# Ordering of Pool placement copies against full-width Pool instructions in the fused convolution and windowed-attention kernel

A Trainium2 kernel in raw Bass, reviewed for correctness before it was run.

## The reference

~~~python
import numpy as np
import jax
import jax.numpy as jnp
def _softmax(x, axis=-1):
    return jax.nn.softmax(x, axis=axis)
def _gelu(x):
    return jax.nn.gelu(x, approximate=True)
def _silu(x):
    return jax.nn.silu(x)
def _sigmoid(x):
    return jax.nn.sigmoid(x)
def _layernorm(x, axis=-1, eps=1e-5):
    m = jnp.mean(x, axis=axis, keepdims=True)
    v = jnp.var(x, axis=axis, keepdims=True)
    return (x - m) / jnp.sqrt(v + eps)
def _scatter_add(tgt, idx, src, axis=0):
    return tgt.at[idx].add(src)
def _segment_sum(src, seg, n):
    return jax.ops.segment_sum(src, seg, n)
kernel_name = 'mk_conv_preact_d2_conv_nchw256_49dd4a'
def setup_inputs(seed: int = 0):
    np.random.seed(seed)
    _w = jnp.asarray
    def _rec_inputs():
        import jax
        import jax.numpy as jnp
        _gk = jax.random.key(seed)
        x = -0.0002023 + 1 * jax.random.normal(jax.random.fold_in(_gk, 1), (8, 256, 56, 56), jnp.float32)
        return x
    x = _rec_inputs()
    def _L0_conv_setup():
        import jax, jax.numpy as jnp
        import numpy as np
        KH, KW = (3, 3)
        PAD = 1
        STRIDE = 1
        IN_CH, OUT_CH = (256, 256)
        SPARSITY = 0.9
        key = jax.random.key(seed)
        kx, kw, km = jax.random.split(key, 3)
        x = jax.random.normal(kx, (8, IN_CH, 56, 56), dtype=jnp.float32)
        in_feats = IN_CH * KH * KW
        w_dense = jax.random.normal(kw, (OUT_CH, in_feats), dtype=jnp.float32) * 0.05
        mask = (jax.random.uniform(km, (OUT_CH, in_feats)) > SPARSITY).astype(jnp.float32)
        weight = w_dense * mask
        return {'x': x, 'weight': weight}
    _L0_conv_all = _L0_conv_setup()
    _L0_conv_in = {k: v for k, v in _L0_conv_all.items() if k in ('weight', )}
    del _L0_conv_all
    def _L1_conv_setup():
        import jax, jax.numpy as jnp
        from jax import lax
        import numpy as np
        WS = 4
        DIM = 8
        HEADS = 32
        TOT = 256
        CIN = 256
        COUT = 256
        NS = 1
        BN_EPS = 1e-05
        def _avg_pool5(x):
            s = lax.reduce_window(x, 0.0, lax.add, (1, 1, 5, 5), (1, 1, 1, 1), [(0, 0), (0, 0), (2, 2), (2, 2)])
            return s / 25.0
        key = jax.random.key(seed)
        k0, k1, k2 = jax.random.split(key, 3)
        B, H, W = (4, 192, 192)
        x = jax.random.normal(k0, (B, CIN, H, W), jnp.float32)
        qkv_w = jax.random.normal(k1, (3 * TOT, CIN), jnp.float32) * 0.02
        proj_w = jax.random.normal(k2, (COUT, TOT * (1 + NS)), jnp.float32) * 0.02
        bn_gamma = jnp.ones((COUT,), jnp.float32)
        bn_beta = jnp.zeros((COUT,), jnp.float32)
        bn_mean = jnp.zeros((COUT,), jnp.float32)
        bn_var = jnp.ones((COUT,), jnp.float32)
        return {'x': x, 'qkv_w': qkv_w, 'proj_w': proj_w, 'bn_gamma': bn_gamma, 'bn_beta': bn_beta, 'bn_mean': bn_mean, 'bn_var': bn_var}
    _L1_conv_all = _L1_conv_setup()
    _L1_conv_in = {k: v for k, v in _L1_conv_all.items() if k in ('qkv_w', 'proj_w', 'bn_gamma', 'bn_beta', 'bn_mean', 'bn_var', )}
    del _L1_conv_all
    return {
        "x": x,
        "L0_conv_weight": _L0_conv_in["weight"],
        "L1_conv_qkv_w": _L1_conv_in["qkv_w"],
        "L1_conv_proj_w": _L1_conv_in["proj_w"],
        "L1_conv_bn_gamma": _L1_conv_in["bn_gamma"],
        "L1_conv_bn_beta": _L1_conv_in["bn_beta"],
        "L1_conv_bn_mean": _L1_conv_in["bn_mean"],
        "L1_conv_bn_var": _L1_conv_in["bn_var"],
    }
def reference(x, L0_conv_weight, L1_conv_qkv_w, L1_conv_proj_w, L1_conv_bn_gamma, L1_conv_bn_beta, L1_conv_bn_mean, L1_conv_bn_var):
    import jax
    import jax.numpy as jnp
    def _L0_conv_ref(x, weight):
        import jax, jax.numpy as jnp
        import numpy as np
        KH, KW = (3, 3)
        PAD = 1
        STRIDE = 1
        IN_CH, OUT_CH = (256, 256)
        SPARSITY = 0.9
        patches = jax.lax.conv_general_dilated_patches(x, filter_shape=(KH, KW), window_strides=(STRIDE, STRIDE), padding=((PAD, PAD), (PAD, PAD)))
        B, F, Ho, Wo = patches.shape
        out = jnp.einsum('of,bfp->bop', weight, patches.reshape(B, F, Ho * Wo))
        return out.reshape(B, weight.shape[0], Ho, Wo)
    def _L1_conv_ref(x, qkv_w, proj_w, bn_gamma, bn_beta, bn_mean, bn_var):
        import jax, jax.numpy as jnp
        from jax import lax
        import numpy as np
        WS = 4
        DIM = 8
        HEADS = 32
        TOT = 256
        CIN = 256
        COUT = 256
        NS = 1
        BN_EPS = 1e-05
        def _avg_pool5(x):
            s = lax.reduce_window(x, 0.0, lax.add, (1, 1, 5, 5), (1, 1, 1, 1), [(0, 0), (0, 0), (2, 2), (2, 2)])
            return s / 25.0
        B, C, H, W = x.shape
        ws = WS
        Hn, Wn = (H // ws, W // ws)
        xw = x.reshape(B, C, Hn, ws, Wn, ws).transpose(0, 2, 4, 1, 3, 5)
        xw = xw.reshape(-1, C, ws, ws)
        N = xw.shape[0]
        qkv = jnp.einsum('nchw,oc->nohw', xw, qkv_w)
        pooled = _avg_pool5(qkv)
        msq = jnp.concatenate([qkv, pooled], axis=1)
        msq = msq.reshape(N, -1, 3 * DIM, ws * ws).transpose(0, 1, 3, 2)
        q = jax.nn.relu(msq[..., :DIM])
        k = jax.nn.relu(msq[..., DIM:2 * DIM])
        v = msq[..., 2 * DIM:]
        v = jnp.pad(v, ((0, 0), (0, 0), (0, 0), (0, 1)), constant_values=1.0)
        kv = jnp.einsum('ngld,nglm->ngdm', k, v)
        out = jnp.einsum('ngld,ngdm->nglm', q, kv)
        out = out[..., :-1] / (out[..., -1:] + 1e-15)
        out = out.transpose(0, 1, 3, 2).reshape(N, -1, ws, ws)
        Cw = out.shape[1]
        out = out.reshape(B, Hn, Wn, Cw, ws, ws).transpose(0, 3, 1, 4, 2, 5)
        out = out.reshape(B, Cw, H, W)
        y = jnp.einsum('nchw,oc->nohw', out, proj_w)
        inv = bn_gamma / jnp.sqrt(bn_var + BN_EPS)
        y = y * inv[None, :, None, None] + (bn_beta - bn_mean * inv)[None, :, None, None]
        return y
    def _gn(v, G=32, eps=1e-5):
        B_, C_, H_, W_ = v.shape
        g = v.reshape(B_, G, C_ // G, H_, W_)
        m = jnp.mean(g, axis=(2, 3, 4), keepdims=True)
        s = jnp.var(g, axis=(2, 3, 4), keepdims=True)
        return ((g - m) / jnp.sqrt(s + eps)).reshape(v.shape)
    def _ln_c(v, eps=1e-6):
        m = jnp.mean(v, axis=1, keepdims=True)
        s = jnp.var(v, axis=1, keepdims=True)
        return (v - m) / jnp.sqrt(s + eps)
    def _ln_t(v, eps=1e-5):
        m = jnp.mean(v, axis=-1, keepdims=True)
        s = jnp.var(v, axis=-1, keepdims=True)
        return (v - m) / jnp.sqrt(s + eps)
    def _to_tokens(v):
        B_, C_, H_, W_ = v.shape
        return v.reshape(B_, C_, H_ * W_).transpose(0, 2, 1)
    def _from_tokens(t, like):
        B_, C_, H_, W_ = like.shape
        return t.transpose(0, 2, 1).reshape(B_, C_, H_, W_)
    x = x + _L0_conv_ref(_gn(x), L0_conv_weight)
    x = x + _L1_conv_ref(_gn(x), L1_conv_qkv_w, L1_conv_proj_w, L1_conv_bn_gamma, L1_conv_bn_beta, L1_conv_bn_mean, L1_conv_bn_var)
    return x
_drawn_inputs = setup_inputs
def setup_inputs(seed=0):
    import zlib
    import numpy as np
    out = dict(_drawn_inputs(seed))
    spreads = {'L1_conv_bn_gamma': (1.0, 0.6),
     'L1_conv_bn_beta': (0.0, 0.1),
     'L1_conv_bn_mean': (0.0, 0.1),
     'L1_conv_bn_var': (1.0, 0.6)}
    factors = {}
    for name, (base, spread) in spreads.items():
        noise = np.random.default_rng([zlib.crc32(name.encode()), seed]).standard_normal(out[name].shape)
        drawn = base * np.exp(spread * noise) if base else spread * noise
        out[name] = jnp.asarray(drawn.astype(out[name].dtype))
    for name, factor in factors.items():
        out[name] = (out[name] * factor).astype(out[name].dtype)
    return out
~~~

## The kernel before

This version failed with a data race:

~~~text
RaceCondition: Serialization hazard (Pool instruction with Q7 core 0 reading SBUF partitions 32-47 then Pool instruction with Q7 core 2 reading SBUF partitions 32-47): the earlier instruction is Pool instruction #23 and engine Pool is only synchronized with Pool instructions through #21 when the current instruction issues; two Q7 cores both reading, or both writing, the same 16 SBUF partitions at the same time can corrupt data and hang the Pool engine (seen on trn2 hardware). Make the Pool engine wait for the earlier instruction's completion before it issues the current one.
Earlier instruction:
I-6921 :  PL TensorScalarPtr wait:S[att_done]>=R[Pool_tmp_6910] out=[dt.float32@kvb_set+131076:[[4032, 32], [144, 14], [1, 36]]] in=[dt.float32@kvm_set+37440:[[1152, 32], [288, 2], [1, 252]], 1, 0] op0=AluOpType.mult reverse0=False op1=AluOpType.add reverse1=False apply_transpose=False is_tensor_scalar_addr=False is_scalar_tensor_tensor=False is_tensor_tensor_scan=False negate_second_output=False  update:S[placed_pool]++1
Current instruction:
I-6935 :  PL TensorTensor wait:S[qraw_ready]>=R[Pool_tmp_6932] out=[dt.float32@qm_set:[[112, 128], [1, 112]]] in=[dt.float32@qraw_set+1:[[448, 128], [4, 112]], dt.float32@qraw_set+2:[[448, 128], [4, 112]]] op=AluOpType.add  update:S[q_step]++1
~~~

~~~python
import numpy as np
import concourse.bass as bass
from concourse import mybir
from contextlib import ExitStack
F32 = mybir.dt.float32
ALU = mybir.AluOpType
ACT = mybir.ActivationFunctionType
B, C, H, W = 8, 256, 56, 56
P = 128
KT = C // P
MT = C // P
HW = H * W
TAPS = 9
PADW = W + 2
WS = 4
TOK = WS * WS
WIN_PER_ROW = W // WS
ROWS = H // WS
ROW_TOK = WIN_PER_ROW * TOK
NWIN = WIN_PER_ROW // 2
TT = NWIN * TOK
TILES = 2 * ROWS
CHUNK_H = 2 * WS
CHUNKS = H // CHUNK_H
CHUNK = CHUNK_H * W
DIM = 8
G = 2 * C // P
HEADS_G = P // DIM
QUADS = P // 32
HEADS_Q = 32 // DIM
KVW = QUADS * HEADS_Q * (DIM + 1)
QW = HEADS_Q * (DIM + 1)
SLOTS = NWIN + 1
GN_GROUP = C // 32
GN_EPS = 1e-5
BN_EPS = 1e-5
DEN_EPS = 1e-15
POOL_SCALE = 1.0 / 25.0
BATCHES = ((0, 3), (3, 2), (5, 2))
T_A = 4
DMA = 16
BANK_Q = 0
BANK_TA = 1
BANK_KV = 2
BANK_S = (3, 4)
BANK_TB = 3
BANK_O = (5, 6, 7)
BANK_C = (5, 6)
PLACE = {"act": ((0, 0), (1, 0), (0, 1)), "pool": ((0, 2), (1, 1), (0, 3), (1, 2)), "dve": ((1, 3),)}
def build(nc, x, w_conv, w_q, w_kv, w_proj, bn, gavg, pool_m, ident, hmask, vinit, out):
    ctx = ExitStack()
    with ctx:
        def sb(name, shape):
            return ctx.enter_context(nc.sbuf_tensor(name, shape, F32))
        def sem(name):
            return ctx.enter_context(nc.semaphore(name))
        wc = sb("wc", [P, KT, TAPS, C])
        wq = sb("wq", [P, KT, C])
        wkv = sb("wkv", [P, KT, 2 * C])
        wp = sb("wp", [P, G, C])
        bnp = sb("bnp", [P, 4, MT])
        gav = sb("gav", [P, P])
        poolm = sb("poolm", [TT, TT])
        idn = sb("idn", [P, P])
        hm = sb("hm", [P, HEADS_Q])
        xs = sb("xs", [P, 2, KT, HW])
        xp = sb("xp", [P, KT, H + 2, PADW])
        st0 = sb("st0", [P, KT, CHUNKS, 6])
        st1 = sb("st1", [P, KT, CHUNKS, 6])
        mv = sb("mv", [P, KT, 2])
        dev = sb("dev", [P, 8, KT])
        gn0 = sb("gn0", [P, 2, KT])
        gn1 = sb("gn1", [P, 2, KT])
        bni = sb("bni", [P, MT])
        bns = sb("bns", [P, MT])
        bnt = sb("bnt", [P, 6, MT])
        xh = sb("xh", [P, 2, KT, ROW_TOK])
        qs = sb("qs", [P, G, 2, ROW_TOK + TOK])
        qraw = sb("qraw", [P, MT * ROW_TOK])
        qh = sb("qh", [P, MT * ROW_TOK])
        qm = sb("qm", [P, MT * ROW_TOK // 4])
        qsum = sb("qsum", [P, MT * ROW_TOK])
        raw = sb("raw", [TT, 2, 2 * C])
        kr = sb("kr", [TT, 2, 2 * C])
        vp = sb("vp", [TT, C])
        ve = sb("ve", [TT, 2, SLOTS, C])
        kvm = sb("kvm", [P, 2, 2, SLOTS, QW])
        kvb = sb("kvb", [P, G, NWIN, KVW])
        den = sb("den", [P, NWIN, HEADS_G])
        rcp = sb("rcp", [P, NWIN, HEADS_G])
        ao = sb("ao", [P, NWIN, P])
        at = sb("at", [P, G, 2, ROW_TOK])
        yb = sb("yb", [P, MT, ROW_TOK])
        ps = ctx.enter_context(nc.psum_tensor("ps", [P, 8, 512], F32))
        x_loaded = sem("x_loaded")
        w_loaded = sem("w_loaded")
        c_loaded = sem("c_loaded")
        ve_loaded = [sem("ve0_loaded"), sem("ve1_loaded")]
        stored = sem("stored")
        conv_done = sem("conv_done")
        gsum_done = sem("gsum_done")
        kv_done = sem("kv_done")
        pool_done = sem("pool_done")
        q_done = sem("q_done")
        ktv_done = sem("ktv_done")
        att_done = sem("att_done")
        tr_done = sem("tr_done")
        proj_done = sem("proj_done")
        raw_ready = sem("raw_ready")
        kp_ready = sem("kp_ready")
        vp_ready = sem("vp_ready")
        placed = {e: sem("placed_" + e) for e in PLACE}
        q_ready = sem("q_ready")
        qraw_ready = sem("qraw_ready")
        at_ready = sem("at_ready")
        y_ready = sem("y_ready")
        root_ready = sem("root_ready")
        set_up = sem("set_up")
        conv_added = sem("conv_added")
        gn_in = sem("gn_in")
        gn_step = sem("gn_step")
        gn_var = sem("gn_var")
        xp_ready = sem("xp_ready")
        st0_done = sem("st0_done")
        st1_done = sem("st1_done")
        bn_ready = sem("bn_ready")
        bn_step = sem("bn_step")
        xh_ready = sem("xh_ready")
        k_ready = sem("k_ready")
        masked = sem("masked")
        den_ready = sem("den_ready")
        rcp_ready = sem("rcp_ready")
        ao_ready = sem("ao_ready")
        qp_ready = sem("qp_ready")
        pad_ready = sem("pad_ready")
        q_step = sem("q_step")
        qsum_ready = sem("qsum_ready")
        out_ready = sem("out_ready")
        block = ctx.enter_context(nc.Block())
        N_ACT, N_POOL, N_DVE = (len(PLACE[e]) for e in ("act", "pool", "dve"))
        def slots(eng, b, slot, last):
            slot(b * TILES - 1, b * ROWS, -1, b, 0, last)
            for t in range(4):
                slot(b * TILES + t, b * ROWS, t, b, 0, last)
            with eng.Fori(1, CHUNKS - 1) as c:
                for t in range(4):
                    slot(b * TILES + c * 4 + t, b * ROWS + c * 2, 4 + t, b, c, last)
            for i in range(TILES - 4, TILES + 2):
                slot(b * TILES + i, b * ROWS + (i // 4) * 2, i, b, i // 4, last)
        def grow(R0, i, r):
            return R0 + (r - (2 * (i // 4) if i >= 0 else 0))
        def lrow(c, i, r):
            return c * 2 + (r - (2 * (i // 4) if i >= 0 else 0))
        def xs_row(par, mt, row, n=ROW_TOK):
            return xs[:, bass.ds(par, 1), mt, bass.ds(row * ROW_TOK, n)]
        def alone(eng, value):
            value = value if isinstance(value, int) else eng.to_reg(value)
            eng.wait_ge(c_loaded, DMA)
            return value
        @block.sync
        def _(sp):
            def load_x(img):
                for kt in range(KT):
                    sp.dma_start(xs[:, bass.ds(img % 2, 1), kt, :],
                                 x[bass.ds(img, 1), kt * P:(kt + 1) * P, :].rearrange("o p n -> p o n")).then_inc(x_loaded, DMA)
            load_x(0)
            for dst, src in ((gav, gavg), (bnp, bn)):
                sp.dma_start(dst[:], src).then_inc(c_loaded, DMA)
            for kt in range(KT):
                sp.dma_start(wc[:, kt], w_conv[:, kt]).then_inc(w_loaded, DMA)
            for dst, src in ((wq, w_q), (wkv, w_kv), (wp, w_proj), (poolm, pool_m), (idn, ident), (hm, hmask)):
                sp.dma_start(dst[:], src).then_inc(c_loaded, DMA)
            for h in range(2):
                sp.dma_start(ve[:, h], vinit).then_inc(c_loaded, DMA)
            sp.wait_ge(c_loaded, 10 * DMA)
            sp.wait_ge(x_loaded, KT * DMA)
            load_x(1)
            def slot(T, R0, i, b, c, last):
                if i + 1 < TILES:
                    par = (i + 1) % 2
                    sp.wait_ge(raw_ready, alone(sp, T + 2))
                    if i >= 0:
                        sp.wait_ge(ktv_done, alone(sp, 2 * T + 1))
                    for w in range(NWIN):
                        sp.dma_start(ve[w * TOK:(w + 1) * TOK, 0, w, :],
                                     raw[w * TOK:(w + 1) * TOK, par, C:2 * C]).then_inc(ve_loaded[0], DMA)
                    sp.wait_ge(vp_ready, alone(sp, T + 2))
                    if i >= 0:
                        sp.wait_ge(ktv_done, alone(sp, 2 * T + 2))
                    for w in range(NWIN):
                        sp.dma_start(ve[w * TOK:(w + 1) * TOK, 1, w, :],
                                     vp[w * TOK:(w + 1) * TOK, :]).then_inc(ve_loaded[1], DMA)
                if i % 2 == 1 and 0 <= (i - 3) // 2 < ROWS:
                    r = (i - 3) // 2
                    sp.wait_ge(out_ready, alone(sp, grow(R0, i, r) + 1))
                    row = lrow(c, i, r)
                    for mt in range(MT):
                        sp.dma_start(out[bass.ds(b, 1), mt * P:(mt + 1) * P, bass.ds(row * ROW_TOK, ROW_TOK)]
                                     .rearrange("o p n -> p o n"),
                                     xs_row(b % 2, mt, row)).then_inc(stored, DMA)
            with sp.Fori(0, B - 2) as b:
                slots(sp, b, slot, False)
                sp.wait_ge(stored, alone(sp, (b + 1) * (MT * ROWS * DMA)))
                load_x(b + 2)
            with sp.Fori(B - 2, B) as b:
                slots(sp, b, slot, False)
            sp.wait_ge(stored, B * MT * ROWS * DMA)
        @block.tensor
        def _(pe):
            def conv(img):
                pe.wait_ge(xp_ready, alone(pe, img + 1))
                with pe.Fori(0, CHUNKS) as c:
                    for mt in range(MT):
                        n = (img * CHUNKS + c) * MT + mt
                        pe.wait_ge(conv_added, n + 1)
                        k = 0
                        for kt in range(KT):
                            for tap in range(TAPS):
                                dy, dx = tap // 3, tap % 3
                                last = nc.tensor.matmul(
                                    ps[:, BANK_C[mt], 0:CHUNK], wc[:, kt, tap, mt * P:(mt + 1) * P],
                                    xp[:, kt, bass.ds(c * CHUNK_H + dy, CHUNK_H), dx:dx + W],
                                    start=(k == 0), stop=(k == KT * TAPS - 1))
                                k += 1
                        last.then_inc(conv_done, 1)
            def group_sums(n):
                for s in range(2):
                    pe.wait_ge(gn_in, 2 * n + s + 1)
                    src = mv[:, :, 0] if s == 0 else dev[:, 1, :]
                    nc.tensor.matmul(ps[:, BANK_Q, s * KT:(s + 1) * KT], gav[:], src,
                                     start=True, stop=True).then_inc(gsum_done, 1)
            def slot(T, R0, i, b, c, last_image):
                par1, par = (i + 1) % 2, i % 2
                if i + 1 < TILES:
                    rp = ((i + 1) // 2) % 2
                    if i % 2 == 1:
                        pe.wait_ge(xh_ready, grow(R0, i, (i + 1) // 2) + 1)
                    if i >= 0:
                        pe.wait_ge(vp_ready, T + 1)
                    off = ((i + 1) % 2) * TT
                    for kt in range(KT):
                        last = nc.tensor.matmul(ps[0:TT, BANK_KV, :], xh[:, rp, kt, off:off + TT],
                                                wkv[:, kt, :], start=(kt == 0), stop=(kt == KT - 1))
                    last.then_inc(kv_done, 1)
                if 1 <= i <= TILES:
                    j = i - 1
                    rp, off = (j // 2) % 2, (j % 2) * TT
                    pe.wait_ge(placed["act"], N_ACT * T)
                    pe.wait_ge(placed["pool"], N_POOL * T)
                    pe.wait_ge(placed["dve"], N_DVE * T)
                    pe.wait_ge(q_ready, grow(R0, i, j // 2) + 1)
                    pe.wait_ge(qp_ready, grow(R0, i, j // 2) + 1)
                    for n, (w0, nw) in enumerate(BATCHES):
                        if j >= 1:
                            pe.wait_ge(ao_ready, 3 * T + (n - 5))
                        for w in range(w0, w0 + nw):
                            for g in range(G):
                                o = off + w * TOK
                                last = nc.tensor.matmul(
                                    ps[32 * g:32 * g + 32, BANK_O[n], (w - w0) * KVW:(w - w0 + 1) * KVW],
                                    qs[:, g, rp, o:o + 2 * TOK], kvb[:, g, w, :], start=True, stop=True)
                        last.then_inc(att_done, 1)
                if i + 1 < TILES:
                    pe.wait_ge(raw_ready, T + 2)
                    nc.tensor.matmul(ps[0:TT, BANK_KV, :], poolm[:], raw[:, par1, :],
                                     start=True, stop=True).then_inc(pool_done, 1)
                if 0 <= i < TILES:
                    for h in range(2):
                        pe.wait_ge(ve_loaded[h], (T + 1) * (NWIN * DMA))
                        pe.wait_ge(k_ready if h == 0 else kp_ready, T + 1)
                        if i >= 1:
                            pe.wait_ge(masked, 2 * T + (h - 1))
                        if i >= 2 and h == 0:
                            pe.wait_ge(at_ready, 2 * T - 2)
                        for gg in range(2):
                            for q in range(QUADS):
                                k0 = h * C + gg * P + 32 * q
                                v0 = gg * P + 32 * q
                                last = nc.tensor.matmul(
                                    ps[32 * q:32 * q + 32, BANK_S[h], gg * C:(gg + 1) * C],
                                    kr[:, par, k0:k0 + 32], ve[:, h, :, v0:v0 + 32], start=True, stop=True)
                        last.then_inc(ktv_done, 1)
                if i % 2 == 1 and i + 1 < TILES:
                    r = (i + 1) // 2
                    if i >= 5:
                        pe.wait_ge(y_ready, grow(R0, i, (i - 5) // 2) + 1)
                    for mt in range(MT):
                        for kt in range(KT):
                            last = nc.tensor.matmul(ps[:, BANK_Q, mt * ROW_TOK:(mt + 1) * ROW_TOK],
                                                    wq[:, kt, mt * P:(mt + 1) * P], xh[:, r % 2, kt, :],
                                                    start=(kt == 0), stop=(kt == KT - 1))
                    last.then_inc(q_done, 1)
                if 1 <= i <= TILES:
                    for n, (w0, w1) in enumerate(((0, T_A), (T_A, NWIN))):
                        pe.wait_ge(ao_ready, 3 * T + (n - 1))
                        if n == 0 and i >= 2:
                            pe.wait_ge(at_ready, 2 * T - 3)
                        if n == 1 and i < TILES:
                            pe.wait_ge(masked, 2 * T + 1)
                        for w in range(w0, w1):
                            last = nc.tensor.transpose(ps[:, BANK_TA if n == 0 else BANK_TB, (w - w0) * P:(w - w0 + 1) * P],
                                                       ao[:, w, :], idn[:])
                        last.then_inc(tr_done, 1)
                if i % 2 == 1 and 0 <= (i - 3) // 2 < ROWS:
                    r = (i - 3) // 2
                    pe.wait_ge(at_ready, 2 * T - 2)
                    if i == TILES - 1 and not last_image:
                        pe.wait_ge(gn_var, 2 * b + 3)
                    if i + 1 < TILES:
                        pe.wait_ge(q_ready, grow(R0, i, (i + 1) // 2) + 1)
                        pe.wait_ge(qraw_ready, grow(R0, i, (i + 1) // 2) + 1)
                    else:
                        pe.wait_ge(y_ready, grow(R0, i, r))
                    for mt in range(MT):
                        for g in range(G):
                            last = nc.tensor.matmul(ps[:, BANK_Q, mt * ROW_TOK:(mt + 1) * ROW_TOK],
                                                    wp[:, g, mt * P:(mt + 1) * P], at[:, g, r % 2, :],
                                                    start=(g == 0), stop=(g == G - 1))
                    last.then_inc(proj_done, 1)
                if i == TILES - 2 and not last_image:
                    pe.wait_ge(y_ready, grow(R0, i, (i - 4) // 2) + 1)
                    group_sums(2 * b + 2)
            pe.wait_ge(c_loaded, 10 * DMA)
            group_sums(0)
            pe.wait_ge(w_loaded, KT * DMA)
            conv(0)
            group_sums(1)
            with pe.Fori(0, B - 1) as b:
                slots(pe, b, slot, False)
                conv(b + 1)
                pe.wait_ge(y_ready, (b + 1) * ROWS)
                pe.wait_ge(at_ready, (b + 1) * (2 * TILES))
                group_sums(2 * b + 3)
            slots(pe, B - 1, slot, True)
        @block.scalar
        def _(act):
            def root(n):
                act.wait_ge(gn_var, n + 1)
                nc.scalar.activation(dev[:, 3, :], dev[:, 2, :], ACT.Sqrt).then_inc(root_ready, 1)
            def slot(T, R0, i, b, c, last_image):
                par1 = (i + 1) % 2
                if i + 1 < TILES:
                    act.wait_ge(kv_done, T + 2)
                    if i >= 1:
                        act.wait_ge(pool_done, T)
                        act.wait_ge(k_ready, T)
                        act.wait_ge(ve_loaded[0], T * (NWIN * DMA))
                    nc.scalar.copy(raw[:, par1, :], ps[0:TT, BANK_KV, :]).then_inc(raw_ready, 1)
                    act.wait_ge(pool_done, T + 2)
                    if i >= 1:
                        act.wait_ge(ktv_done, 2 * T)
                    nc.scalar.activation(kr[:, par1, C:2 * C], ps[0:TT, BANK_KV, 0:C], ACT.Relu,
                                         scale=POOL_SCALE).then_inc(kp_ready, 1)
                    if i >= 0:
                        act.wait_ge(ve_loaded[1], (T + 1) * (NWIN * DMA))
                    nc.scalar.activation(vp[:], ps[0:TT, BANK_KV, C:2 * C], ACT.Copy,
                                         scale=POOL_SCALE).then_inc(vp_ready, 1)
                if 0 <= i < TILES:
                    for h, q in PLACE["act"]:
                        act.wait_ge(masked, 2 * T + (h + 1))
                        if i >= 1:
                            act.wait_ge(att_done, 3 * T)
                        s = slice(32 * q, 32 * q + 32)
                        nc.scalar.copy(kvb[s, 2 * h:2 * h + 2, :, q * QW:(q + 1) * QW],
                                       kvm[s, h, :, 0:NWIN, :]).then_inc(placed["act"], 1)
                if i % 2 == 1 and i + 1 < TILES:
                    r = (i + 1) // 2
                    act.wait_ge(q_done, grow(R0, i, r) + 1)
                    if i >= 3:
                        act.wait_ge(att_done, 3 * T - 3)
                    nc.scalar.activation(qs[:, 0:MT, r % 2, 0:ROW_TOK],
                                         ps[:, BANK_Q, 0:MT * ROW_TOK].rearrange("p (m n) -> p m n", m=MT),
                                         ACT.Relu).then_inc(q_ready, 1)
                    if i >= 1:
                        act.wait_ge(qsum_ready, grow(R0, i, r))
                    nc.scalar.copy(qraw[:], ps[:, BANK_Q, 0:MT * ROW_TOK]).then_inc(qraw_ready, 1)
                if 1 <= i <= TILES:
                    j = i - 1
                    rp, off = (j // 2) % 2, (j % 2) * TT
                    for n, (w0, w1) in enumerate(((0, T_A), (T_A, NWIN))):
                        act.wait_ge(tr_done, 2 * T + (n - 1))
                        src = ps[:, BANK_TA if n == 0 else BANK_TB, 0:(w1 - w0) * P]
                        nc.scalar.copy(
                            at[:, :, rp, off + w0 * TOK:off + w1 * TOK].rearrange("p g (w t) -> p w g t", t=TOK),
                            src.rearrange("p (w g t) -> p w g t", g=G, t=2 * TOK)[:, :, :, 0:TOK]).then_inc(at_ready, 1)
                if i % 2 == 1 and 0 <= (i - 3) // 2 < ROWS:
                    r = (i - 3) // 2
                    act.wait_ge(proj_done, grow(R0, i, r) + 1)
                    if r >= 1:
                        act.wait_ge(out_ready, grow(R0, i, r))
                    for mt in range(MT):
                        last = nc.scalar.activation(yb[:, mt, :], ps[:, BANK_Q, mt * ROW_TOK:(mt + 1) * ROW_TOK],
                                                    ACT.Identity, bias=bns[:, mt:mt + 1], scale=bni[:, mt:mt + 1])
                    last.then_inc(y_ready, 1)
                if i == TILES - 1 and not last_image:
                    root(2 * b + 2)
            act.wait_ge(bn_step, 1)
            nc.scalar.activation(bnt[:, 1, :], bnt[:, 0, :], ACT.Sqrt).then_inc(bn_ready, 1)
            root(0)
            root(1)
            act.wait_ge(bn_step, 6)
            act.wait_ge(c_loaded, 10 * DMA)
            with act.Fori(0, B - 1) as b:
                slots(act, b, slot, False)
                act.wait_ge(out_ready, (b + 1) * ROWS)
                act.wait_ge(qsum_ready, (b + 1) * ROWS)
                root(2 * b + 3)
            slots(act, B - 1, slot, True)
        @block.vector
        def _(dve):
            def flat(ap):
                return ap.rearrange("p o n -> p (o n)")
            def step(n, k, ins):
                ins.then_inc(gn_step, 1)
                dve.wait_ge(gn_step, 8 * n + k)
            def group_norm_start(n, stats, dst):
                for kt in range(KT):
                    last = nc.vector.bn_aggr(mv[:, kt, :], stats[:, kt, :, :].rearrange("p c s -> p (c s)"))
                last.then_inc(gn_in, 1)
                dve.wait_ge(gn_in, 2 * n + 1)
                dve.wait_ge(gsum_done, 2 * n + 1)
                step(n, 1, nc.vector.tensor_copy(dst[:, 0, :], ps[:, BANK_Q, 0:KT]))
                step(n, 2, nc.vector.tensor_tensor(dev[:, 0, :], mv[:, :, 0], dst[:, 0, :], ALU.subtract))
                step(n, 3, nc.vector.tensor_tensor(dev[:, 7, :], dev[:, 0, :], dev[:, 0, :], ALU.mult))
                nc.vector.tensor_tensor(dev[:, 1, :], dev[:, 7, :], mv[:, :, 1], ALU.add).then_inc(gn_in, 1)
                dve.wait_ge(gsum_done, 2 * n + 2)
                nc.vector.tensor_scalar(dev[:, 2, :], ps[:, BANK_Q, KT:2 * KT], GN_EPS, None,
                                        ALU.add).then_inc(gn_var, 1)
            def group_norm_end(n, dst):
                dve.wait_ge(gn_var, n + 1)
                dve.wait_ge(root_ready, n + 1)
                step(n, 4, nc.vector.reciprocal(dev[:, 4, :], dev[:, 3, :]))
                step(n, 5, nc.vector.tensor_tensor(dev[:, 5, :], dev[:, 4, :], dev[:, 2, :], ALU.mult))
                step(n, 6, nc.vector.tensor_tensor(dev[:, 6, :], dev[:, 5, :], dev[:, 3, :], ALU.add))
                step(n, 7, nc.vector.tensor_scalar(dev[:, 7, :], dev[:, 6, :], 0.5, None, ALU.mult))
                step(n, 8, nc.vector.reciprocal(dst[:, 1, :], dev[:, 7, :]))
            def stats_x(par, c):
                for kt in range(KT):
                    last = nc.vector.bn_stats(st0[:, kt, bass.ds(c, 1), :].rearrange("p o s -> p (o s)"),
                                              flat(xs[:, bass.ds(par, 1), kt, bass.ds(c * CHUNK, CHUNK)]))
                return last
            def fill_xp(img, par):
                for kt in range(KT):
                    last = nc.vector.tensor_scalar(
                        xp[:, kt, 1:H + 1, 1:W + 1],
                        xs[:, bass.ds(par, 1), kt, :].rearrange("p o (y x) -> p (o y) x", x=W),
                        gn0[:, 0, kt:kt + 1], gn0[:, 1, kt:kt + 1], ALU.subtract, ALU.mult)
                last.then_inc(xp_ready, 1)
            def conv(img):
                par = img % 2
                with dve.Fori(0, CHUNKS) as c:
                    for mt in range(MT):
                        n = (img * CHUNKS + c) * MT + mt
                        dve.wait_ge(conv_done, n + 1)
                        dst = flat(xs[:, bass.ds(par, 1), mt, bass.ds(c * CHUNK, CHUNK)])
                        nc.vector.tensor_tensor(dst, dst, ps[:, BANK_C[mt], 0:CHUNK], ALU.add).then_inc(conv_added, 1)
                        dve.wait_ge(conv_added, n + 3)
                        nc.vector.bn_stats(st1[:, mt, bass.ds(c, 1), :].rearrange("p o s -> p (o s)"), dst).then_inc(st1_done, 1)
                dve.wait_ge(st1_done, alone(dve, (img + 1) * (CHUNKS * MT)))
            def normalize_row(b, row, rp):
                for kt in range(KT):
                    src = xs[:, bass.ds(b % 2, 1), kt, bass.ds(row * ROW_TOK, ROW_TOK)]
                    last = nc.vector.tensor_scalar(
                        xh[:, rp, kt, :].rearrange("p (w r c) -> p w r c", r=WS, c=WS),
                        src.rearrange("p o (r w c) -> p (o w) r c", r=WS, c=WS),
                        gn1[:, 0, kt:kt + 1], gn1[:, 1, kt:kt + 1], ALU.subtract, ALU.mult)
                last.then_inc(xh_ready, 1)
            def slot(T, R0, i, b, c, last_image):
                par1 = (i + 1) % 2
                if i == -1:
                    normalize_row(b, 0, 0)
                if i + 1 < TILES:
                    dve.wait_ge(raw_ready, T + 2)
                    if i >= 1:
                        dve.wait_ge(ktv_done, 2 * T - 1)
                    nc.vector.tensor_scalar(kr[:, par1, 0:C], raw[:, par1, 0:C], 0.0, None, ALU.max).then_inc(k_ready, 1)
                if i % 2 == 0 and i < TILES:
                    r = i // 2
                    dve.wait_ge(qsum_ready, grow(R0, i, r) + 1)
                    if i >= 4:
                        dve.wait_ge(att_done, 3 * T - 6)
                    nc.vector.tensor_scalar(qs[:, MT:G, r % 2, 0:ROW_TOK],
                                            qsum[:].rearrange("p (m n) -> p m n", m=MT),
                                            POOL_SCALE, 0.0, ALU.mult, ALU.max).then_inc(qp_ready, 1)
                if 1 <= i <= TILES:
                    for n, (w0, nw) in enumerate(BATCHES):
                        dve.wait_ge(att_done, 3 * T + (n - 2))
                        o = ps[:, BANK_O[n], 0:nw * KVW].rearrange("p (w h m) -> p w h m", w=nw, m=DIM + 1)
                        nc.vector.tensor_scalar(den[:, w0:w0 + nw, :], o[:, :, :, DIM], DEN_EPS, None,
                                                ALU.add).then_inc(den_ready, 1)
                        dve.wait_ge(den_ready, 3 * T + (n - 2))
                        nc.vector.reciprocal(rcp[:, w0:w0 + nw, :], den[:, w0:w0 + nw, :]).then_inc(rcp_ready, 1)
                        dve.wait_ge(rcp_ready, 3 * T + (n - 2))
                        if i >= 2 and n == 0:
                            dve.wait_ge(tr_done, 2 * T - 2)
                        nc.vector.tensor_tensor(
                            ao[:, w0:w0 + nw, :].rearrange("p w (h m) -> p w h m", m=DIM), o[:, :, :, 0:DIM],
                            rcp[:, w0:w0 + nw, :].unsqueeze(3).to_broadcast([P, nw, HEADS_G, DIM]),
                            ALU.mult).then_inc(ao_ready, 1)
                if i % 2 == 0 and (i + 2) // 2 < ROWS:
                    r = (i + 2) // 2
                    if i >= 2:
                        dve.wait_ge(kv_done, T)
                        dve.wait_ge(q_done, grow(R0, i, r) - 1)
                    normalize_row(b, lrow(c, i, r), r % 2)
                if 0 <= i < TILES:
                    for h in range(2):
                        dve.wait_ge(ktv_done, 2 * T + (h + 1))
                        if i >= 1:
                            for e in PLACE:
                                dve.wait_ge(placed[e], len(PLACE[e]) * T)
                        kv = ps[:, BANK_S[h], :]
                        nc.vector.tensor_tensor(
                            kvm[:, h, :, :, :].rearrange("p g s (i m) -> p (g s) i m", m=DIM + 1)[:, :, :, 0:DIM],
                            kv.rearrange("p (s i m) -> p s i m", i=HEADS_Q, m=DIM),
                            hm[:].unsqueeze(1).unsqueeze(3).to_broadcast([P, 2 * SLOTS, HEADS_Q, DIM]), ALU.mult)
                        nc.vector.tensor_tensor(
                            kvm[:, h, :, 0:NWIN, :].rearrange("p g s (i m) -> p g s i m", m=DIM + 1)[:, :, :, :, DIM],
                            kv.rearrange("p (g s) -> p g s", g=2)[:, :, NWIN * 32:NWIN * 32 + NWIN]
                            .unsqueeze(3).to_broadcast([P, 2, NWIN, HEADS_Q]),
                            hm[:].unsqueeze(1).unsqueeze(1).to_broadcast([P, 2, NWIN, HEADS_Q]),
                            ALU.mult).then_inc(masked, 1)
                    for h, q in PLACE["dve"]:
                        dve.wait_ge(masked, 2 * T + (h + 1))
                        if i >= 1:
                            dve.wait_ge(att_done, 3 * T)
                        s = slice(32 * q, 32 * q + 32)
                        nc.vector.tensor_copy(kvb[s, 2 * h:2 * h + 2, :, q * QW:(q + 1) * QW],
                                              kvm[s, h, :, 0:NWIN, :]).then_inc(placed["dve"], 1)
                if not last_image:
                    if i % 4 == 1 and i < TILES:
                        if i == 1:
                            dve.wait_ge(x_loaded, (b + 2) * (KT * DMA))
                        stats_x((b + 1) % 2, c).then_inc(st0_done, 1)
                    if i == TILES - 2:
                        dve.wait_ge(st0_done, alone(dve, (b + 1) * CHUNKS))
                        group_norm_start(2 * b + 2, st0, gn0)
                    if i == TILES - 1:
                        group_norm_end(2 * b + 2, gn0)
                        fill_xp(b + 1, (b + 1) % 2)
            nc.vector.memset(kvb[:], 0.0).then_inc(set_up, 1)
            nc.vector.memset(qs[:, :, :, ROW_TOK:], 0.0).then_inc(set_up, 1)
            dve.wait_ge(set_up, 2)
            dve.wait_ge(c_loaded, 10 * DMA)
            nc.vector.tensor_scalar(bnt[:, 0, :], bnp[:, 3, :], BN_EPS, None, ALU.add).then_inc(bn_step, 1)
            dve.wait_ge(bn_step, 1)
            dve.wait_ge(bn_ready, 1)
            nc.vector.reciprocal(bnt[:, 2, :], bnt[:, 1, :]).then_inc(bn_step, 1)
            dve.wait_ge(bn_step, 2)
            nc.vector.tensor_tensor(bnt[:, 3, :], bnt[:, 2, :], bnt[:, 0, :], ALU.mult).then_inc(bn_step, 1)
            dve.wait_ge(bn_step, 3)
            nc.vector.tensor_tensor(bnt[:, 4, :], bnt[:, 3, :], bnt[:, 1, :], ALU.add).then_inc(bn_step, 1)
            dve.wait_ge(bn_step, 4)
            nc.vector.tensor_scalar(bnt[:, 5, :], bnt[:, 4, :], 0.5, None, ALU.mult).then_inc(bn_step, 1)
            dve.wait_ge(bn_step, 5)
            nc.vector.reciprocal(bnt[:, 2, :], bnt[:, 5, :]).then_inc(bn_step, 1)
            dve.wait_ge(bn_step, 6)
            nc.vector.tensor_tensor(bni[:], bnp[:, 0, :], bnt[:, 2, :], ALU.mult).then_inc(bn_step, 1)
            dve.wait_ge(bn_step, 7)
            nc.vector.tensor_tensor(bnt[:, 3, :], bnp[:, 2, :], bni[:], ALU.mult).then_inc(bn_step, 1)
            dve.wait_ge(bn_step, 8)
            nc.vector.tensor_tensor(bns[:], bnp[:, 1, :], bnt[:, 3, :], ALU.subtract).then_inc(bn_step, 1)
            nc.vector.memset(dev[:, 0, :], 0.0).then_inc(conv_added, 1)
            nc.vector.memset(dev[:, 1, :], 0.0).then_inc(conv_added, 1)
            dve.wait_ge(x_loaded, KT * DMA)
            for c in range(CHUNKS):
                stats_x(0, c).then_inc(st0_done, 1)
            dve.wait_ge(st0_done, CHUNKS)
            dve.wait_ge(conv_added, 2)
            group_norm_start(0, st0, gn0)
            group_norm_end(0, gn0)
            dve.wait_ge(pad_ready, 4)
            fill_xp(0, 0)
            conv(0)
            group_norm_start(1, st1, gn1)
            group_norm_end(1, gn1)
            with dve.Fori(0, B - 1) as b:
                slots(dve, b, slot, False)
                conv(b + 1)
                group_norm_start(2 * b + 3, st1, gn1)
                group_norm_end(2 * b + 3, gn1)
            slots(dve, B - 1, slot, True)
        @block.gpsimd
        def _(pool):
            def slot(T, R0, i, b, c, last_image):
                if 0 <= i < TILES:
                    for h, q in PLACE["pool"]:
                        pool.wait_ge(masked, alone(pool, 2 * T + (h + 1)))
                        if i >= 1:
                            pool.wait_ge(att_done, alone(pool, 3 * T))
                        s = slice(32 * q, 32 * q + 32)
                        nc.gpsimd.tensor_scalar(kvb[s, 2 * h:2 * h + 2, :, q * QW:(q + 1) * QW],
                                                kvm[s, h, :, 0:NWIN, :], 1.0, 0.0,
                                                ALU.mult, ALU.add).then_inc(placed["pool"], 1)
                if i % 2 == 1 and i + 1 < TILES:
                    r = (i + 1) // 2
                    n = grow(R0, i, r)
                    pool.wait_ge(qraw_ready, n + 1)
                    col = qraw[:].rearrange("p (a c) -> p a c", c=WS)
                    hcol = qh[:].rearrange("p (a c) -> p a c", c=WS)
                    nc.gpsimd.tensor_tensor(qm[:], col[:, :, 1], col[:, :, 2], ALU.add).then_inc(q_step, 1)
                    pool.wait_ge(q_step, 6 * n + 1)
                    nc.gpsimd.tensor_tensor(hcol[:, :, 3], qm[:], col[:, :, 3], ALU.add)
                    nc.gpsimd.tensor_tensor(hcol[:, :, 0], qm[:], col[:, :, 0], ALU.add).then_inc(q_step, 1)
                    pool.wait_ge(q_step, 6 * n + 2)
                    nc.gpsimd.tensor_tensor(hcol[:, :, 1:3], hcol[:, :, 0:1].to_broadcast([P, MT * ROW_TOK // 4, 2]),
                                            col[:, :, 3:4].to_broadcast([P, MT * ROW_TOK // 4, 2]),
                                            ALU.add).then_inc(q_step, 1)
                    pool.wait_ge(q_step, 6 * n + 3)
                    row = qh[:].rearrange("p (a r c) -> p a r c", r=WS, c=WS)
                    srow = qsum[:].rearrange("p (a r c) -> p a r c", r=WS, c=WS)
                    mid = qm[:].rearrange("p (a c) -> p a c", c=WS)
                    nc.gpsimd.tensor_tensor(mid, row[:, :, 1, :], row[:, :, 2, :], ALU.add).then_inc(q_step, 1)
                    pool.wait_ge(q_step, 6 * n + 4)
                    if i >= 1:
                        pool.wait_ge(qp_ready, n)
                    nc.gpsimd.tensor_tensor(srow[:, :, 3, :], mid, row[:, :, 3, :], ALU.add).then_inc(q_step, 1)
                    nc.gpsimd.tensor_tensor(srow[:, :, 0, :], mid, row[:, :, 0, :], ALU.add).then_inc(q_step, 1)
                    pool.wait_ge(q_step, 6 * n + 6)
                    nc.gpsimd.tensor_tensor(srow[:, :, 1:3, :],
                                            srow[:, :, 0:1, :].to_broadcast([P, MT * WIN_PER_ROW, 2, WS]),
                                            row[:, :, 3:4, :].to_broadcast([P, MT * WIN_PER_ROW, 2, WS]),
                                            ALU.add).then_inc(qsum_ready, 1)
                if i % 2 == 1 and 0 <= (i - 3) // 2 < ROWS:
                    r = (i - 3) // 2
                    pool.wait_ge(y_ready, grow(R0, i, r) + 1)
                    for mt in range(MT):
                        xrow = xs_row(b % 2, mt, lrow(c, i, r)) \
                            .rearrange("p o (r w c) -> p (o w) r c", r=WS, c=WS)
                        last = nc.gpsimd.tensor_tensor(
                            xrow, yb[:, mt, :].rearrange("p (w r c) -> p w r c", r=WS, c=WS), xrow, ALU.add)
                    last.then_inc(out_ready, 1)
            for dst in (xp[:, :, 0, :], xp[:, :, H + 1, :], xp[:, :, 1:H + 1, 0], xp[:, :, 1:H + 1, W + 1]):
                nc.gpsimd.memset(dst, 0.0).then_inc(pad_ready, 1)
            with pool.Fori(0, B) as b:
                slots(pool, b, slot, False)
def kernel(x, L0_conv_weight, L1_conv_qkv_w, L1_conv_proj_w, L1_conv_bn_gamma, L1_conv_bn_beta,
           L1_conv_bn_mean, L1_conv_bn_var):
    import concourse.bacc as bacc
    from concourse.bass_utils import run_bass_kernel_spmd
    def channels_first(w, split):
        return np.ascontiguousarray(w.reshape((split, P) + w.shape[1:]).swapaxes(0, 1))
    conv = channels_first(np.asarray(L0_conv_weight).reshape(C, C, TAPS).transpose(1, 2, 0), KT)
    heads = np.asarray(L1_conv_qkv_w).reshape(C // DIM, 3, DIM, C).transpose(3, 1, 0, 2).reshape(C, 3 * C)
    qkv = channels_first(heads, KT)
    proj = channels_first(np.asarray(L1_conv_proj_w).T, G)
    bn = np.stack([np.asarray(v).reshape(MT, P).T for v in
                   (L1_conv_bn_gamma, L1_conv_bn_beta, L1_conv_bn_mean, L1_conv_bn_var)], axis=1)
    chan = np.arange(P)
    gavg = (chan[:, None] // GN_GROUP == chan[None, :] // GN_GROUP).astype(np.float32) / GN_GROUP
    tok = np.arange(TT)
    y, xx = tok % TOK // WS, tok % WS
    pool_m = ((tok[:, None] // TOK == tok[None, :] // TOK) & (abs(y[:, None] - y[None, :]) <= 2)
              & (abs(xx[:, None] - xx[None, :]) <= 2)).astype(np.float32)
    hmask = (chan[:, None] % 32 // DIM == np.arange(HEADS_Q)[None, :]).astype(np.float32)
    vinit = np.zeros((TT, SLOTS, C // 32, 32), np.float32)
    vinit[tok, NWIN, :, tok // TOK] = 1.0
    arrays = {
        "x": np.asarray(x).reshape(B, C, HW), "w_conv": conv,
        "w_q": np.ascontiguousarray(qkv[:, :, 0:C]), "w_kv": np.ascontiguousarray(qkv[:, :, C:]),
        "w_proj": proj, "bn": np.ascontiguousarray(bn), "gavg": gavg, "pool_m": pool_m,
        "ident": np.eye(P, dtype=np.float32), "hmask": hmask, "vinit": vinit.reshape(TT, SLOTS, C),
    }
    nc = bacc.Bacc("TRN2", target_bir_lowering=False, num_devices=1)
    args = [nc.dram_tensor(n, a.shape, F32, kind="ExternalInput").ap() for n, a in arrays.items()]
    out = nc.dram_tensor("out", (B, C, H, W), F32, kind="ExternalOutput").ap()
    build(nc, *args, out.rearrange("b c h w -> b c (h w)"))
    r = run_bass_kernel_spmd(nc, [arrays], core_ids=[0])
    return r.results[0]["out"]
~~~

## The change

The Pool engine runs two kinds of work: 32-partition copies of masked KV blocks into `kvb`, and 128-partition additions for the pooled Q sums and the residual. The two kinds map SBUF partitions to different Q7 cores. The change makes Pool wait for its own earlier work whenever it switches kind: on `qsum_ready` and `out_ready` before the copies of an even slot, and on `placed["pool"]` before the additions of an odd slot. The arithmetic and data layout are unchanged.

~~~diff
--- before.py
+++ after.py
@@ -583,8 +583,12 @@
         @block.gpsimd
         def _(pool):
             def slot(T, R0, i, b, c, last_image):
                 if 0 <= i < TILES:
+                    if i % 2 == 0:
+                        pool.wait_ge(qsum_ready, alone(pool, grow(R0, i, i // 2) + 1))
+                        if i >= 4:
+                            pool.wait_ge(out_ready, alone(pool, grow(R0, i, (i - 4) // 2) + 1))
                     for h, q in PLACE["pool"]:
                         pool.wait_ge(masked, alone(pool, 2 * T + (h + 1)))
                         if i >= 1:
                             pool.wait_ge(att_done, alone(pool, 3 * T))
@@ -594,8 +598,10 @@
                                                 ALU.mult, ALU.add).then_inc(placed["pool"], 1)
                 if i % 2 == 1 and i + 1 < TILES:
                     r = (i + 1) // 2
                     n = grow(R0, i, r)
+                    if i >= 1:
+                        pool.wait_ge(placed["pool"], N_POOL * (T + 1))
                     pool.wait_ge(qraw_ready, n + 1)
                     col = qraw[:].rearrange("p (a c) -> p a c", c=WS)
                     hcol = qh[:].rearrange("p (a c) -> p a c", c=WS)
                     nc.gpsimd.tensor_tensor(qm[:], col[:, :, 1], col[:, :, 2], ALU.add).then_inc(q_step, 1)
@@ -623,8 +629,10 @@
                                             ALU.add).then_inc(qsum_ready, 1)
                 if i % 2 == 1 and 0 <= (i - 3) // 2 < ROWS:
                     r = (i - 3) // 2
                     pool.wait_ge(y_ready, grow(R0, i, r) + 1)
+                    if i == TILES - 1:
+                        pool.wait_ge(placed["pool"], N_POOL * (T + 1))
                     for mt in range(MT):
                         xrow = xs_row(b % 2, mt, lrow(c, i, r)) \
                             .rearrange("p o (r w c) -> p (o w) r c", r=WS, c=WS)
                         last = nc.gpsimd.tensor_tensor(
~~~

## The check

The check is the build for the chip, then a run in the instruction-level simulator with its race detector on. The run must end, and the outputs must be finite and agree with the reference within bounds. The ways it can end:

A. it passes
B. a data race: two accesses to the same memory (SBUF, PSUM or DRAM) that nothing orders, a PSUM bank conflict among them
C. a semaphore race: a wait that different increments can meet, or an increment or clear that is not ordered with a wait and can change what the wait sees
D. deadlock or hang: instructions wait on each other for ever, whether the build finds the cycle, the simulator stops, or the run times out
E. NaN or inf turns up in an output or on the way
F. wrong values: finite, but they differ from the reference by more than the check allows
G. a read of memory that was never written or still holds another tile's data, or an access out of bounds
H. the build refuses the kernel: no space, an operand or instruction that the hardware rules do not allow, or a check of the builder such as low-precision accumulation
I. the chip stops the program with an error

## The review, before the run

**New Pool waits**

Slots run i = -1..29 with `T = b*28 + i`. Full-width work occurs only in odd slots and placements in slots 0..27, so the kind changes between odd and even slots and inside odd slots.

- Even i, `qsum_ready >= grow(R0, i, i // 2) + 1`: slot i-1 produced row i/2, giving `b*14 + i/2 + 1`. The count matches.
- Even i >= 4, `out_ready`: slot i-1 finished row (i-4)/2. In the `Fori` body, i = 4 gives `b*14 + 2c - 1` and i = 6 gives `b*14 + 2c`. Both are right.
- Slot 0 of a later image: the awaited Q sum of slot -1 was issued after the residual add of slot 29, so that add is covered too.
- Odd i, `N_POOL * (T + 1)`: four increments per slot make this exactly slot i's last copy.
- Slot 27 has no Q sums, and `if i == TILES - 1` covers its residual add. Slots 29 and -1 follow no new copies.
- Placements among themselves all use cores 0 and 1, which run in order.
- Every added wait is on an instruction Pool has already issued, so none can close a cycle. Each semaphore has only Pool as producer.

The reported hazard is closed. The old run stopped at slot 1 of image 0, so everything later must stand on its own.

**Checked and found ordered**

- `raw`, `kr`, `vp`, `ve`: the waits on `ve_loaded`, `ktv_done`, `k_ready` and `pool_done` match their counts, and image starts are covered by PE order.
- `kvb`: `att_done >= 3*T` before writing, all three `placed` counts before reading.
- `kvm`: `placed[e] >= len*T` before it is overwritten.
- `qs`, `qraw`, `qsum`, `qm`, `qh`: six `q_step` increments per row match the waits.
- Banks Q, KV, O and C: each is evacuated before reuse, including the conv/attention sharing of banks 5 and 6.
- `st0_done >= (b+1)*CHUNKS` is seven short because of the preamble, but slot 26's own `masked` and `den_ready` waits already cover the statistics.
- Pooling, block masks, denominator column, padded query tokens and Newton square roots agree with the reference. No unwritten byte is read.

**Least trusted place: bank 3 at slot 28 of the last image**

`BANK_TB = 3` is also `BANK_S[0]`. ACT reads the second transpose group from it in slots 1..28. For slots 2..27 PE may reuse the bank because the KTV matmul waits `pe.wait_ge(at_ready, 2 * T - 2)`. Slot 28 runs no KTV matmul, so that wait vanishes.

The transposes of slot 28 wait `at_ready >= 2*T - 3` for n = 0, which is only slot 27's first copy, out of bank 1. For n = 1 they wait `ao_ready >= 3*T`, and `if n == 1 and i < TILES` drops the `masked` wait. Slot 27's copy out of bank 3 is increment `2*T - 2`, and nothing here asks for it.

Looking for another path:
- `placed["act"] >= N_ACT*T` covers slot 27's ACT copies, which precede the `at` copies in ACT's order.
- The projection of slot 27 waits `at_ready` only through slot 26, and `y_ready` only through row 11.
- Pool's slot-27 residual add comes after its placements, and PE and DVE do not wait on it by slot 28.
- In images 0..6, DVE's `group_norm_end` at slot 27 waits `root_ready`. ACT raises it after the bank-3 copy, and this reaches PE through `ao_ready`.
- In image 7, `last_image` removes both `root` and `group_norm_end`, so that path is gone.

With b = 7, T = 224. PE writes `ps[:, 3, 0:384]` with `at_ready >= 445` established, while the ACT read of the same columns is increment 446. In time the copy almost surely finishes first, but no wait requires it. A detector that credits a wait only with the increments it demands will report this; one that credits everything already arrived may not.

Chances: A 0.35, B 0.54, C 0.03, D 0.02, E 0.01, F 0.02, G 0.01, H 0.01, I 0.01.

Forecast: B.

## The result

The version failed with a data race.

~~~text
PsumBankConflict: PSUM bank conflict (core 0): PE WRITE(ps) and the earlier Activation READ(ps) both use PSUM bank 3, partitions 0-31, and nothing orders them: the earlier instruction is Activation instruction #2251 and engine PE is only synchronized with Activation instructions through #2250. Two engines may not access one 2048-byte PSUM bank within the same 32-partition quadrant at the same time, reads included and whether or not their bytes overlap (here partitions 0-127 on Activation and 0-127 on PE): the bank is one single-ported RAM per partition and the hardware does not arbitrate. On trn2 the NEFF runs to completion and NRT reports TRAINIUM_NC_ERROR_TYPE_PSUM_COLLISION (NRT_EXEC_COMPLETED_WITH_ERR, code 1004), a colliding read can return corrupted data and a colliding Activation or DVE write is mostly dropped; measured for every pairing of a PE write, an Activation read or write and a DVE read or write in one block, clean across quadrants and across banks. Order the two with a semaphore wait, or put them on different banks. (neuron-cc's scheduler fences such pairs, in a pass concourse does not run; Tile serializes the accesses to each PSUM bank.)
Prior Instruction I-5000 : ACT TensorCopy wait:S[tr_done]>=446 out=[dt.float32@at_set+288:[[1792, 128], [16, 3], [448, 4], [1, 16]]] in=[dt.float32@ps_set+1536:[[4096, 128], [32, 12], [1, 16]]]  update:S[at_ready]++1
Current Instruction I-4027 :  PE Matmult wait:S[ao_ready]>=672 out=[dt.float32@ps_set+1536:[[4096, 128], [1, 128]]] in=[dt.float32@idn_set:[[128, 128], [1, 128]], dt.float32@ao_set+512:[[896, 128], [1, 128]]] start_tensor_calc=True stop_tensor_calc=True is_transpose=True tile_size=(128, 128) tile_position=(0, 0) 
~~~

## The repair

A later version passed the same check. Against the failing version:

~~~diff
--- before.py
+++ after.py
@@ -297,6 +297,8 @@
                             pe.wait_ge(at_ready, 2 * T - 3)
                         if n == 1 and i < TILES:
                             pe.wait_ge(masked, 2 * T + 1)
+                        elif n == 1:
+                            pe.wait_ge(at_ready, 2 * T - 2)
                         for w in range(w0, w1):
                             last = nc.tensor.transpose(ps[:, BANK_TA if n == 0 else BANK_TB, (w - w0) * P:(w - w0 + 1) * P],
                                                        ao[:, w, :], idn[:])
~~~

## Why

**The fault**

PSUM bank 3 has two uses. The code sets `BANK_S = (3, 4)` and `BANK_TB = 3`, so the bank holds the first KTV product and also the second group of transposed attention outputs. ACT copies the transposes out of it and then increments `at_ready`.

Each slot with 1 <= i <= 28 raises `at_ready` twice. With `T = 28*b + i`, the copy out of bank 1 is increment `2*T - 1` and the copy out of bank 3 is increment `2*T`.

For slots 2 to 27, PE cannot write bank 3 too early. Its KTV matmuls wait `pe.wait_ge(at_ready, 2 * T - 2)`, which is the previous slot's copy out of bank 3. Those matmuls stand under `if 0 <= i < TILES:`, so slot 28 does not run them. Slot 28 still transposes, under `if 1 <= i <= TILES:`.

What remains in slot 28 is too weak:

- The n = 0 transposes wait `pe.wait_ge(at_ready, 2 * T - 3)`, which is only the previous copy out of bank 1.
- The n = 1 transposes wait `pe.wait_ge(ao_ready, 3 * T + (n - 1))`.
- The `masked` wait is dropped by `if n == 1 and i < TILES:`.

**The numbers in the message**

The PE instruction waits `S[ao_ready]>=672`. With n = 1, `3*T = 672` gives T = 224, which is image 7, slot 28. Its output offset 1536 is bank 3 at 512 columns per bank.

The ACT instruction waits `S[tr_done]>=446`. With n = 1, `2*T = 446` gives T = 223, which is image 7, slot 27. It reads bank 3 and makes `at_ready` increment 446. PE had asked only for 445. The tool puts PE one ACT instruction short, `#2250` against `#2251`, and the two copies stand next to each other in ACT's loop.

**Why only the last image**

In images 0 to 6, ACT runs `root(2 * b + 2)` at the end of slot 27, after its bank-3 copy. DVE waits for `root_ready` inside `group_norm_end`, then produces the `ao` tiles of slot 28, and PE waits for those. That indirect chain orders the pair. In image 7, `last_image` is true, so `root` and `group_norm_end` are both skipped. The report fits: it names T = 224 and no earlier slot 28.

**The relation to the change**

None of the added Pool waits touches PE, ACT or bank 3. The lines at fault are the same in the version before, whose run stopped at a Pool hazard first. This run no longer reports that hazard, and a later version that keeps these waits passed.

**The repair**

The repair adds `elif n == 1:` with `pe.wait_ge(at_ready, 2 * T - 2)`. For T = 224 this is 446, exactly the copy named in the message. It restores the order that the missing KTV wait gave, so it cures the fault and does not merely quiet the checker. It cannot block for ever: slot 28 has by then already waited for ACT's slot-27 placement copies through `placed["act"]`, and the `at` copies that follow them need `tr_done` 445 and 446, which PE issued in slot 27, before the new wait. In images 0 to 6 it repeats an order already present.

**Not settled**

No run shows whether the two accesses would overlap in time.

## On a chip

It could do harm: the skill's page "PSUM — Partial Sum Buffer" says that a TensorE write against a ScalarE read in one bank and quadrant at the same time raises `PSUM_COLLISION`, ends with status 1004 and can give the reader wrong data. The code leaves only timing to keep the two apart in slot 28 of the last image; whether they would in fact overlap on a chip is not shown.

## The review in hindsight

The review was right in letter, place and numbers. The deciding step was to ask, of a bank with two users, which wait guards it in the slot where one user no longer runs: "Slot 28 runs no KTV matmul, so that wait vanishes." It then named the missing increment: "PE writes `ps[:, 3, 0:384]` with `at_ready >= 445` established, while the ACT read of the same columns is increment 446."

It did not stop at the missing direct wait. It looked for indirect paths through `placed`, `y_ready`, Pool and `root_ready`, and found that the last one exists in images 0 to 6 and is removed by `last_image`. The tool's values 672 and 446 match its T = 224 and the slot before it.

Its 0.35 for a pass rested on doubt whether the detector credits a wait only with the increments it demands. The run reported the race, which agrees with the first of the two behaviours it described. No real flaw shows.

## What to carry to other kernels

When a PSUM bank serves two purposes in a software pipeline, check the drain slots, where one purpose stops: a wait attached to the stopped work disappears with it. Check the last trip of the outer loop separately, since an ordering may hold only through work for the next image that the last trip skips. When a repair clears one reported race, the run may go further, so trace the later slots of the unchanged engines too.
